# Start-up loads redistributed between the two DMA-issuing queues, the bias wait moved later, and the down projection's operand order and waits rearranged

A Trainium2 kernel in raw Bass, reviewed for correctness before it was run.

## The reference

~~~python
import numpy as np
import jax
import jax.numpy as jnp
def _softmax(x, axis=-1):
    return jax.nn.softmax(x, axis=axis)
def _gelu(x):
    return jax.nn.gelu(x, approximate=True)
def _silu(x):
    return jax.nn.silu(x)
def _sigmoid(x):
    return jax.nn.sigmoid(x)
def _layernorm(x, axis=-1, eps=1e-05):
    m = jnp.mean(x, axis=axis, keepdims=True)
    v = jnp.var(x, axis=axis, keepdims=True)
    return (x - m) / jnp.sqrt(v + eps)
def _scatter_add(tgt, idx, src, axis=0):
    return tgt.at[idx].add(src)
def _segment_sum(src, seg, n):
    return jax.ops.segment_sum(src, seg, n)
kernel_name = 'mk_xattn_ffn_d1_seqx_r4_b1a4cf'
def setup_inputs(seed: int=0):
    np.random.seed(seed)
    _w = jnp.asarray
    def _rec_inputs():
        import jax
        import jax.numpy as jnp
        _rk = jax.random.key(seed)
        x = 7.22e-05 + 1 * jax.random.normal(jax.random.fold_in(_rk, 1), (4, 512, 512), jnp.float32)
        _lenS = 512 - jax.random.randint(jax.random.fold_in(_rk, 7), (4,), 0, max(1, 512 // 4) + 1, jnp.int32)
        _lenS2 = 512 - jax.random.randint(jax.random.fold_in(_rk, 8), (4,), 0, max(1, 512 // 4) + 1, jnp.int32)
        _ctx_1024P = jax.random.normal(jax.random.fold_in(_rk, 11), (4, 16, 256), jnp.float32)
        _ctx_1024c = jax.random.dirichlet(jax.random.fold_in(_rk, 511), 0.3 * jnp.ones((16,), jnp.float32), (4, 512))
        _ctx_1024t = jnp.einsum('bsk,bkd->bsd', _ctx_1024c, _ctx_1024P)
        _ctx_1024t = _ctx_1024t * jax.lax.rsqrt(jnp.mean(jnp.square(_ctx_1024t)) + 1e-12) * 0.953939
        ctx_1024 = 2.81802e-05 + 1.00001 * (_ctx_1024t + 0.3 * jax.random.normal(jax.random.fold_in(_rk, 611), (4, 512, 256), jnp.float32))
        return (x, ctx_1024)
    x, ctx_1024 = _rec_inputs()
    def _L0_xattn_setup():
        import jax, jax.numpy as jnp
        import numpy as np
        key = jax.random.key(seed)
        ks = jax.random.split(key, 6)
        B, L, N, C, D = (8, 128, 512, 256, 128)
        return {'teacher_logits': jax.random.normal(ks[0], (B, L, N), dtype=jnp.float32), 'teacher_features': jax.random.normal(ks[1], (B, N, C), dtype=jnp.float32), 'Wq': jax.random.normal(ks[2], (D, C), dtype=jnp.float32) * (1.0 / np.sqrt(C)), 'bq': jnp.zeros((D,), dtype=jnp.float32), 'Wk': jax.random.normal(ks[3], (D, C), dtype=jnp.float32) * (1.0 / np.sqrt(C)), 'bk': jnp.zeros((D,), dtype=jnp.float32)}
    _L0_xattn_all = _L0_xattn_setup()
    _L0_xattn_in = {k: v for k, v in _L0_xattn_all.items() if k in ('Wq', 'bq', 'Wk', 'bk')}
    del _L0_xattn_all
    def _L0_ffn_setup():
        import jax, jax.numpy as jnp
        import numpy as np
        D_MODEL = 512
        D_FF = 2048
        GSIZE = 64
        ACT_BITS = 8
        QB = 2 ** (ACT_BITS - 1) - 1
        EPS = 1e-05
        def _ste(x, q):
            return x + jax.lax.stop_gradient(q - x)
        def _quant_weight_1b(w):
            scale = jnp.mean(jnp.abs(w))
            return _ste(w, jnp.sign(w) * scale)
        def _quant_act(x):
            shp = x.shape
            xg = x.reshape(shp[:-1] + (shp[-1] // GSIZE, GSIZE))
            s = jnp.clip(jnp.max(jnp.abs(xg), axis=-1, keepdims=True), EPS, None)
            q = jnp.round(jnp.clip(xg * (QB / s), -QB, QB)) * (s / QB)
            return _ste(x, q.reshape(shp))
        def _bitlinear(x, w):
            return _quant_act(x) @ _quant_weight_1b(w).T
        key = jax.random.key(seed)
        kx, k1, k2, k3 = jax.random.split(key, 4)
        x = jax.random.normal(kx, (4, 512, D_MODEL), dtype=jnp.float32)
        w1 = jax.random.normal(k1, (D_FF, D_MODEL), dtype=jnp.float32) * 0.02
        w2 = jax.random.normal(k2, (D_FF, D_MODEL), dtype=jnp.float32) * 0.02
        w3 = jax.random.normal(k3, (D_MODEL, D_FF), dtype=jnp.float32) * 0.02
        return {'x': x, 'w1': w1, 'w2': w2, 'w3': w3}
    _L0_ffn_all = _L0_ffn_setup()
    _L0_ffn_in = {k: v for k, v in _L0_ffn_all.items() if k in ('w1', 'w2', 'w3')}
    del _L0_ffn_all
    return {'x': x, 'ctx_1024': ctx_1024, 'L0_xattn_Wq': _L0_xattn_in['Wq'], 'L0_xattn_bq': _L0_xattn_in['bq'], 'L0_xattn_Wk': _L0_xattn_in['Wk'], 'L0_xattn_bk': _L0_xattn_in['bk'], 'L0_ffn_w1': _L0_ffn_in['w1'], 'L0_ffn_w2': _L0_ffn_in['w2'], 'L0_ffn_w3': _L0_ffn_in['w3']}
def reference(x, ctx_1024, L0_xattn_Wq, L0_xattn_bq, L0_xattn_Wk, L0_xattn_bk, L0_ffn_w1, L0_ffn_w2, L0_ffn_w3):
    import jax
    import jax.numpy as jnp
    def _L0_xattn_ref(teacher_logits, teacher_features, Wq, bq, Wk, bk):
        import jax, jax.numpy as jnp
        import numpy as np
        query = jnp.einsum('bnc,dc->bnd', teacher_features, Wq) + bq
        key = jnp.einsum('bnc,dc->bnd', teacher_features, Wk) + bk
        energy = jnp.einsum('bnd,bmd->bnm', query, key)
        attention = jax.nn.softmax(energy, axis=-1)
        x_m = jnp.einsum('bln,bmn->blm', teacher_logits, attention)
        return x_m
    def _L0_ffn_ref(x, w1, w2, w3):
        import jax, jax.numpy as jnp
        import numpy as np
        D_MODEL = 512
        D_FF = 2048
        GSIZE = 64
        ACT_BITS = 8
        QB = 2 ** (ACT_BITS - 1) - 1
        EPS = 1e-05
        def _ste(x, q):
            return x + jax.lax.stop_gradient(q - x)
        def _quant_weight_1b(w):
            scale = jnp.mean(jnp.abs(w))
            return _ste(w, jnp.sign(w) * scale)
        def _quant_act(x):
            shp = x.shape
            xg = x.reshape(shp[:-1] + (shp[-1] // GSIZE, GSIZE))
            s = jnp.clip(jnp.max(jnp.abs(xg), axis=-1, keepdims=True), EPS, None)
            q = jnp.round(jnp.clip(xg * (QB / s), -QB, QB)) * (s / QB)
            return _ste(x, q.reshape(shp))
        def _bitlinear(x, w):
            return _quant_act(x) @ _quant_weight_1b(w).T
        h = jax.nn.silu(_bitlinear(x, w1)) * _bitlinear(x, w2)
        return _bitlinear(h, w3)
    x = x + _L0_xattn_ref(_layernorm(x, axis=-1), ctx_1024, L0_xattn_Wq, L0_xattn_bq, L0_xattn_Wk, L0_xattn_bk)
    x = x + _L0_ffn_ref(_layernorm(x, axis=-1), L0_ffn_w1, L0_ffn_w2, L0_ffn_w3)
    return x
_drawn_inputs = setup_inputs
def setup_inputs(seed=0):
    import zlib
    import numpy as np
    out = dict(_drawn_inputs(seed))
    spreads = {'L0_xattn_bq': (0.0, 0.1), 'L0_xattn_bk': (0.0, 0.1)}
    factors = {}
    for name, (base, spread) in spreads.items():
        noise = np.random.default_rng([zlib.crc32(name.encode()), seed]).standard_normal(out[name].shape)
        drawn = base * np.exp(spread * noise) if base else spread * noise
        out[name] = jnp.asarray(drawn.astype(out[name].dtype))
    for name, factor in factors.items():
        out[name] = (out[name] * factor).astype(out[name].dtype)
    return out
~~~

## The kernel before

This version passed the check below.

~~~python
from contextlib import ExitStack
import concourse.bass as bass
from concourse import mybir
ALU = mybir.AluOpType
ACT = mybir.ActivationFunctionType
AX = mybir.AxisListType
F32 = mybir.dt.float32
F32R = mybir.dt.float32r
I8 = mybir.dt.int8
BF16 = mybir.dt.bfloat16
P = 128
GROUP = 64
QB = 127.0
EPS = 1e-5
def xattn_ffn(nc, x, ctx_in, wq, bq, wk, bk, w1, w2, w3, out):
    B, L, N = x.shape
    C = ctx_in.shape[2]
    D = wq.shape[0]
    F = w1.shape[0]
    M = N
    LT = L // P
    NT = N // P
    CT = C // P
    T = B * LT
    CH = 512
    NCH = F // CH
    KC = CH // P
    G = CH // GROUP
    FB = F // B
    FT = FB // P
    MB = M // B
    assert D == P and N == CH and FB == CH and MB == P and M == CH and NCH == 4 and LT == 4
    x_rows = x.rearrange("b (t p) n -> b p t n", p=P)
    ctx_rows = ctx_in.rearrange("b (t p) c -> b p t c", p=P)
    w1_dram = w1.rearrange("(b t p) k -> b p t k", b=B, p=P)
    w2_dram = w2.rearrange("(b t p) k -> b p t k", b=B, p=P)
    w3_dram = w3.rearrange("(b p) f -> b p f", b=B)
    out_rows = out.rearrange("b (t p) n -> (b t) p n", p=P)
    with ExitStack() as stack:
        def sb(name, shape, dt=F32, at=stack):
            return at.enter_context(nc.sbuf_tensor(name, shape, dt))
        def sem(name):
            return stack.enter_context(nc.semaphore(name))
        xs = sb("xs", [P, T, N])
        w1t = sb("w1t", [P, NT, F], F32R)
        w2t = sb("w2t", [P, NT, F], F32R)
        w3t = sb("w3t", [P, F // P, M], F32R)
        ident = sb("ident", [P, P])
        ident16 = sb("ident16", [P, P], BF16)
        mean_of_all = sb("mean_of_all", [P, P])
        abs_sums = sb("abs_sums", [P, 3, B])
        abs_sum = sb("abs_sum", [P, 3])
        scales = sb("scales", [P, 3])
        minus_half = sb("minus_half", [P, LT])
        stats = sb("stats", [P, LT, 6])
        mean_var = sb("mean_var", [P, LT, 2])
        var_eps = sb("var_eps", [P, LT])
        rstd = sb("rstd", [P, LT])
        wqk = sb("wqk", [P, 2, C])
        wqkt = sb("wqkt", [P, 2, CT, D])
        bqk = sb("bqk", [P, 2])
        ctxt = sb("ctxt", [P, CT, N])
        qkt = sb("qkt", [P, 2, N])
        nmax = sb("nmax", [P, NT])
        psum_row = sb("psum_row", [P, NT])
        inv_row = sb("inv_row", [P, NT])
        pt = sb("pt", [P, NT, N])
        xnt = sb("xnt", [P, NT, L])
        early = ExitStack()
        xn = sb("xn", [P, LT, N], at=early)
        probs = sb("probs", [P, NT, N], at=early)
        cs = sb("cs", [P, NT, C], at=early)
        w_rows = [sb(f"w_rows{i}", [P, F], at=early) for i in range(2)]
        w_sign = sb("w_sign", [P, 3, F], BF16, at=early)
        early.close()
        x1n = sb("x1n", [P, M])
        in_max = sb("in_max", [P, G])
        in_step = sb("in_step", [P, G])
        in_inv = sb("in_inv", [P, G])
        in_int = sb("in_int", [P, M], I8)
        in_deq = sb("in_deq", [P, M])
        in_hi = sb("in_hi", [P, 2, NT, P], F32R)
        in_lo = sb("in_lo", [P, 2, NT, P], F32R)
        silu = sb("silu", [P, 2, CH])
        hid_max = sb("hid_max", [P, G])
        hid_step = sb("hid_step", [P, G])
        hid_inv = sb("hid_inv", [P, G])
        hid = sb("hid", [P, 2, CH])
        hid_int = sb("hid_int", [P, CH], I8)
        hid_deq = sb("hid_deq", [P, 2, CH])
        hid_hi = sb("hid_hi", [P, 2, KC, P], F32R)
        hid_lo = sb("hid_lo", [P, 2, KC, P], F32R)
        outs = sb("outs", [P, 2, M])
        bank = [stack.enter_context(nc.psum_tensor(f"bank{i}", [P, CH], F32)) for i in range(8)]
        CTXT_BANK = [bank[0], bank[1]]
        SIGN_BANK = [bank[i] for i in (2, 5, 1, 4, 3, 2)]
        QK_BANK = [bank[7], bank[0]]
        ENERGY_BANK = [bank[6], bank[7], bank[0], bank[1]]
        VALUE_BANK = [bank[4], bank[3], bank[2], bank[5]]
        LAST_SIGN_BANK = [bank[i] for i in (2, 5, 1, 4, 6, 7)]
        LAST_VALUE_BANK = [bank[4], bank[3], bank[5], bank[4]]
        XNT_BANK = [bank[6], bank[7], bank[0], bank[1]]
        PT_BANK = [bank[4], bank[5], bank[6], bank[7]]
        UP_BANK = [[bank[0], bank[1]], [bank[2], bank[3]]]
        DOWN_BANK = [bank[4], bank[5]]
        TURN_BANK = [bank[6], bank[7]]
        ident_ready = sem("ident_ready")
        ident16_ready = sem("ident16_ready")
        consts_ready = sem("consts_ready")
        wqk_loaded = sem("wqk_loaded")
        bqk_loaded = sem("bqk_loaded")
        ctx_loaded = sem("ctx_loaded")
        x_loaded = sem("x_loaded")
        w_loaded = [sem(f"w{i + 1}_loaded") for i in range(3)]
        wqk_turned = sem("wqk_turned")
        wqkt_ready = sem("wqkt_ready")
        ctx_turned = sem("ctx_turned")
        ctxt_ready = sem("ctxt_ready")
        w_signed = sem("w_signed")
        w_turned = sem("w_turned")
        signs_ready = sem("signs_ready")
        abs_summed = sem("abs_summed")
        abs_total = sem("abs_total")
        scale_summed = sem("scale_summed")
        scales_ready = sem("scales_ready")
        qk_done = sem("qk_done")
        qkt_ready = sem("qkt_ready")
        energy_done = sem("energy_done")
        max_ready = sem("max_ready")
        exp_done = sem("exp_done")
        inv_ready = sem("inv_ready")
        probs_ready = sem("probs_ready")
        probs_turned = sem("probs_turned")
        pt_ready = sem("pt_ready")
        stats_ready = sem("stats_ready")
        mean_var_ready = sem("mean_var_ready")
        var_eps_ready = sem("var_eps_ready")
        rstd_ready = sem("rstd_ready")
        xn_ready = sem("xn_ready")
        xn_turned = sem("xn_turned")
        xnt_ready = sem("xnt_ready")
        values_done = sem("values_done")
        x1_ready = sem("x1_ready")
        up_done = sem("up_done")
        silu_done = sem("silu_done")
        hid_done = sem("hid_done")
        hid_max_done = sem("hid_max_done")
        hid_step_done = sem("hid_step_done")
        hid_inv_done = sem("hid_inv_done")
        hid_int_done = sem("hid_int_done")
        hid_deq_done = sem("hid_deq_done")
        hid_turned = sem("hid_turned")
        hid_hi_done = sem("hid_hi_done")
        hid_lo_done = sem("hid_lo_done")
        down_done = sem("down_done")
        in_stats_done = sem("in_stats_done")
        in_mean_var_done = sem("in_mean_var_done")
        in_var_eps_done = sem("in_var_eps_done")
        in_rstd_done = sem("in_rstd_done")
        x1n_done = sem("x1n_done")
        in_max_done = sem("in_max_done")
        in_step_done = sem("in_step_done")
        in_inv_done = sem("in_inv_done")
        in_int_done = sem("in_int_done")
        in_deq_done = sem("in_deq_done")
        in_turned = sem("in_turned")
        in_hi_done = sem("in_hi_done")
        in_lo_done = sem("in_lo_done")
        out_done = sem("out_done")
        out_stored = [sem(f"out_stored{i}") for i in range(2)]
        block = stack.enter_context(nc.Block())
        @block.sync
        def _(sp):
            def load_rows(b):
                if b > 0:
                    sp.wait_ge(ctx_turned, 2 * b)
                    sp.dma_start(cs[:], ctx_rows[b]).then_inc(ctx_loaded, 16)
                    sp.wait_ge(x_loaded, 16 * b)
                sp.dma_start(xs[:, LT * b:LT * b + LT, :], x_rows[b]).then_inc(x_loaded, 16)
            def load_weights(b, n):
                dst = w_rows[n % 2][:]
                if n < 2:
                    dst = dst.rearrange("p (t k) -> p t k", t=FT)
                before = 3 * b + (0, -1, 1)[n]
                if before > 0:
                    sp.wait_ge(w_signed, before)
                    sp.wait_ge(abs_summed, before)
                sp.dma_start(dst, (w1_dram, w2_dram, w3_dram)[n][b]).then_inc(w_loaded[n], 16)
            sp.dma_start(wqk[:, 0, :], wq).then_inc(wqk_loaded, 16)
            sp.dma_start(wqk[:, 1, :], wk).then_inc(wqk_loaded, 16)
            load_rows(0)
            load_weights(0, 0)
            load_weights(0, 1)
            for b in range(1, B):
                load_rows(b)
                load_weights(b - 1, 2)
                load_weights(b, 1)
                load_weights(b, 0)
            load_weights(B - 1, 2)
            def store(i, first):
                for s in range(2):
                    if s == 0 and not first:
                        sp.wait_ge(out_stored[1], 16 * i)
                    sp.wait_ge(out_done, 2 * i + s + 1)
                    sp.dma_start(out_rows[2 * i + s], outs[:, s, :]).then_inc(out_stored[s], 16)
            store(0, True)
            with sp.Fori(1, T // 2) as i:
                store(i, False)
            for s in range(2):
                sp.wait_ge(out_stored[s], 16 * (T // 2))
        @block.gpsimd
        def _(pool):
            nc.gpsimd.memset(ident[:], 0.0).then_inc(ident_ready, 1)
            pool.wait_ge(ident_ready, 1)
            nc.gpsimd.affine_select(out=ident[:], in_=ident[:], compare_op=ALU.not_equal, fill=1.0, base=0,
                                    pattern=[[-1, P]], channel_multiplier=1).then_inc(ident_ready, 1)
            pool.wait_ge(ident_ready, 2)
            nc.gpsimd.tensor_copy(ident16[:], ident[:]).then_inc(ident16_ready, 1)
            nc.gpsimd.memset(mean_of_all[:], 1.0 / (F * M)).then_inc(consts_ready, 1)
            nc.gpsimd.memset(minus_half[:], -0.5).then_inc(consts_ready, 1)
            pool.wait_ge(consts_ready, 2)
            with pool.Fori(0, B) as b:
                pool.wait_ge(var_eps_ready, b + 1)
                nc.gpsimd.tensor_tensor(rstd[:], var_eps[:], minus_half[:], ALU.pow).then_inc(rstd_ready, 1)
            with pool.Fori(0, T) as t:
                pool.wait_ge(in_var_eps_done, t + 1)
                nc.gpsimd.tensor_tensor(rstd[:, 0:1], var_eps[:, 0:1], minus_half[:, 0:1],
                                        ALU.pow).then_inc(in_rstd_done, 1)
        @block.tensor
        def _(pe):
            def turn_weights(b, n, banks=SIGN_BANK):
                which, j = n // 2, n % 2
                dst = banks[n][:].bitcast(BF16)
                if j == 0:
                    pe.wait_ge(w_signed, 3 * b + n // 2 + 1)
                for i in range(2 * FT):
                    if which == 2:
                        col = (8 * j + i) * P
                    else:
                        col = (i % FT) * M + (2 * j + i // FT) * P
                    mm = nc.tensor.transpose(dst[:, i * P:(i + 1) * P], w_sign[:, which, col:col + P], ident16[:])
                mm.then_inc(w_turned, 1)
            def values(b, lt, banks):
                for nt in range(NT):
                    if lt == 0:
                        pe.wait_ge(pt_ready, 4 * b - 3 + nt)
                    mm = nc.tensor.matmul(banks[lt][:], xnt[:, nt, lt * P:(lt + 1) * P], pt[:, nt, :],
                                          start=(nt == 0), stop=(nt == NT - 1))
                mm.then_inc(values_done, 1)
            def attention(b, first):
                if not first:
                    pe.wait_ge(xnt_ready, 4 * b)
                pe.wait_ge(ctx_loaded, 16 * b + 16)
                for c in range(CT):
                    for nt in range(NT):
                        mm = nc.tensor.transpose(CTXT_BANK[c][:, nt * P:(nt + 1) * P],
                                                 cs[:, nt, c * P:(c + 1) * P], ident[:])
                    mm.then_inc(ctx_turned, 1)
                if not first:
                    values(b, 0, VALUE_BANK)
                pe.wait_ge(ctxt_ready, 2 * b + 2)
                for i in range(2):
                    for c in range(CT):
                        mm = nc.tensor.matmul(QK_BANK[i][:], wqkt[:, i, c, :], ctxt[:, c, :],
                                              start=(c == 0), stop=(c == CT - 1))
                    mm.then_inc(qk_done, 1)
                if not first:
                    pe.wait_ge(signs_ready, 6 * b - 6)
                    turn_weights(b - 1, 0)
                    values(b, 1, VALUE_BANK)
                    turn_weights(b - 1, 1)
                    turn_weights(b - 1, 2)
                pe.wait_ge(qkt_ready, 2 * b + 2)
                for mt in range(NT):
                    if mt == 3 and not first:
                        pe.wait_ge(signs_ready, 6 * b - 3)
                    nc.tensor.matmul(ENERGY_BANK[mt][:], qkt[:, 0, mt * P:(mt + 1) * P], qkt[:, 1, :],
                                     start=True, stop=True).then_inc(energy_done, 1)
                if not first:
                    pe.wait_ge(x1_ready, 4 * b - 3)
                    turn_weights(b - 1, 3)
                    values(b, 2, VALUE_BANK)
                    pe.wait_ge(x1_ready, 4 * b - 2)
                    turn_weights(b - 1, 4)
                    values(b, 3, VALUE_BANK)
                    pe.wait_ge(x1_ready, 4 * b - 1)
                    turn_weights(b - 1, 5)
                pe.wait_ge(xn_ready, 4 * b + 4)
                for nt in range(NT):
                    pe.wait_ge(exp_done, 4 * b + nt + 1)
                    for lt in range(LT):
                        mm = nc.tensor.transpose(XNT_BANK[nt][:, lt * P:(lt + 1) * P],
                                                 xn[:, lt, nt * P:(nt + 1) * P], ident[:])
                    mm.then_inc(xn_turned, 1)
                pe.wait_ge(probs_ready, 4 * b + 4)
                for nt in range(NT):
                    if nt == 0 and not first:
                        pe.wait_ge(signs_ready, 6 * b - 2)
                    if nt == 1 and not first:
                        pe.wait_ge(x1_ready, 4 * b)
                    if nt >= 2:
                        pe.wait_ge(xnt_ready, 4 * b + nt - 1)
                    for mt in range(NT):
                        mm = nc.tensor.transpose(PT_BANK[nt][:, mt * P:(mt + 1) * P],
                                                 probs[:, mt, nt * P:(nt + 1) * P], ident[:])
                    mm.then_inc(probs_turned, 1)
            def turn_input(t, slot, n):
                pe.wait_ge(in_deq_done, t + 1)
                for k in range(NT):
                    mm = nc.tensor.transpose(TURN_BANK[n % 2][:, k * P:(k + 1) * P],
                                             in_deq[:, k * P:(k + 1) * P], ident[:])
                mm.then_inc(in_turned, 1)
            def up(i, s, first):
                slot = s // 4
                if s % 4 == 0:
                    pe.wait_ge(in_lo_done, 2 * i + slot + 1)
                if not first or s >= 2:
                    pe.wait_ge(hid_done, 8 * i + s - 1)
                for k in range(NT):
                    if k == NT // 2 and not (first and s < 2):
                        turn_hidden(8 * i + s - 2, (s - 2) % 8, first)
                    for part in (in_hi, in_lo):
                        for y, w in ((0, w1t), (1, w2t)):
                            mm = nc.tensor.matmul(UP_BANK[s % 2][y][:], part[:, slot, k, :],
                                                  w[:, k, (s % 4) * CH:(s % 4 + 1) * CH],
                                                  start=(k == 0 and part is in_hi),
                                                  stop=(k == NT - 1 and part is in_lo))
                mm.then_inc(up_done, 1)
            def turn_hidden(c, s, first):
                pe.wait_ge(hid_deq_done, c + 1)
                if s % 4 == 2:
                    pe.wait_ge(hid_lo_done, c)
                if first and s == 0:
                    pe.wait_ge(signs_ready, 6 * B)
                n = 5 * (s // 4) + (3, 4, 6, 7)[s % 4]
                for k in range(KC):
                    mm = nc.tensor.transpose(TURN_BANK[n % 2][:, k * P:(k + 1) * P],
                                             hid_deq[:, s % 2, k * P:(k + 1) * P], ident[:])
                mm.then_inc(hid_turned, 1)
            def down(c, s, tile, first):
                pe.wait_ge(hid_lo_done, c + 1)
                if s == 0 and first:
                    pe.wait_ge(x1_ready, T)
                elif s % 4 == 0 and not first:
                    pe.wait_ge(out_done, tile - 1)
                n = 0
                for k in range(KC):
                    for part in (hid_hi, hid_lo):
                        mm = nc.tensor.matmul(DOWN_BANK[s // 4][:], part[:, s % 2, k, :],
                                              w3t[:, (s % 4) * KC + k, :],
                                              start=(s % 4 == 0 and n == 0),
                                              stop=(s % 4 == 3 and n == 2 * KC - 1))
                        n += 1
                mm.then_inc(down_done, 1)
            def pair(i, first):
                for s in range(8):
                    c = 8 * i + s
                    if s % 4 == 0 and not (first and s == 0):
                        turn_input(2 * i + s // 4, s // 4, 5 * (s // 4))
                    if not first or s >= 3:
                        down(c - 3, (s - 3) % 8, 2 * i + (s - 3) // 4, first)
                    if first and s == 1:
                        pe.wait_ge(abs_total, 1)
                        pe.wait_ge(consts_ready, 2)
                        nc.tensor.matmul(TURN_BANK[1][:, 0:3], mean_of_all[:], abs_sum[:],
                                         start=True, stop=True).then_inc(scale_summed, 1)
                        turn_weights(B - 1, 4, LAST_SIGN_BANK)
                        values(B, 3, LAST_VALUE_BANK)
                        pe.wait_ge(scales_ready, 1)
                        turn_weights(B - 1, 5, LAST_SIGN_BANK)
                        pe.wait_ge(x1_ready, T - 2)
                    up(i, s, first)
            pe.wait_ge(ident_ready, 2)
            pe.wait_ge(wqk_loaded, 32)
            for i in range(2):
                for c in range(CT):
                    mm = nc.tensor.transpose(bank[7][:, (CT * i + c) * P:(CT * i + c + 1) * P],
                                             wqk[:, i, c * P:(c + 1) * P], ident[:])
            mm.then_inc(wqk_turned, 1)
            pe.wait_ge(wqkt_ready, 1)
            attention(0, True)
            pe.wait_ge(ident16_ready, 1)
            with pe.Fori(1, B) as b:
                attention(b, False)
            pe.wait_ge(xnt_ready, T)
            values(B, 0, LAST_VALUE_BANK)
            pe.wait_ge(signs_ready, 6 * B - 6)
            turn_weights(B - 1, 0, LAST_SIGN_BANK)
            values(B, 1, LAST_VALUE_BANK)
            turn_weights(B - 1, 1, LAST_SIGN_BANK)
            turn_weights(B - 1, 2, LAST_SIGN_BANK)
            turn_input(0, 0, 0)
            pe.wait_ge(x1_ready, T - 3)
            turn_weights(B - 1, 3, LAST_SIGN_BANK)
            pe.wait_ge(signs_ready, 6 * B - 4)
            values(B, 2, LAST_VALUE_BANK)
            pe.wait_ge(signs_ready, 6 * B - 2)
            pair(0, True)
            with pe.Fori(1, T // 2) as i:
                pair(i, False)
            last = NCH * T
            turn_hidden(last - 2, 6, False)
            down(last - 3, 5, T - 1, False)
            down(last - 2, 6, T - 1, False)
            turn_hidden(last - 1, 7, False)
            down(last - 1, 7, T - 1, False)
        @block.scalar
        def _(act):
            def take_signs(b, n):
                act.wait_ge(w_loaded[n], 16 * b + 16)
                nc.scalar.activation(w_sign[:, n, :], w_rows[n % 2][:], ACT.Sign).then_inc(w_signed, 1)
            def store_signs(b, n, banks=SIGN_BANK):
                which, j = n // 2, n % 2
                act.wait_ge(w_turned, 6 * b + n + 1)
                src = banks[n][:].bitcast(BF16)
                if which == 2:
                    dst = w3t[:, 8 * j:8 * j + 8, bass.ds(MB * b, MB)]
                    src = src.rearrange("p (i m) -> p i m", i=8)
                else:
                    dst = (w1t, w2t)[which][:, 2 * j:2 * j + 2, bass.ds(FB * b, FB)]
                    src = src.rearrange("p (k f) -> p k f", k=2)
                nc.scalar.copy(dst, src).then_inc(signs_ready, 1)
            def attention(b, first):
                for c in range(CT):
                    act.wait_ge(ctx_turned, 2 * b + c + 1)
                    if not first:
                        act.wait_ge(qk_done, 2 * b)
                    nc.scalar.copy(ctxt[:, c, :], CTXT_BANK[c][:]).then_inc(ctxt_ready, 1)
                if not first:
                    take_signs(b - 1, 0)
                for i in range(2):
                    act.wait_ge(qk_done, 2 * b + i + 1)
                    if not first:
                        act.wait_ge(energy_done, 4 * b)
                    nc.scalar.activation(qkt[:, i, :], QK_BANK[i][:], ACT.Identity,
                                         bias=bqk[:, i:i + 1]).then_inc(qkt_ready, 1)
                if not first:
                    store_signs(b - 1, 0)
                    take_signs(b - 1, 1)
                    for n in range(1, 3):
                        store_signs(b - 1, n)
                    take_signs(b - 1, 2)
                for mt in range(NT):
                    act.wait_ge(max_ready, 4 * b + mt + 1)
                    if not first:
                        act.wait_ge(probs_turned, 4 * b)
                    nc.scalar.activation(probs[:, mt, :], ENERGY_BANK[mt][:], ACT.Exp, bias=nmax[:, mt:mt + 1],
                                         accum_out=psum_row[:, mt:mt + 1]).then_inc(exp_done, 1)
                if not first:
                    for n in range(3, 6):
                        store_signs(b - 1, n)
                for nt in range(NT):
                    act.wait_ge(probs_turned, 4 * b + nt + 1)
                    if not first:
                        act.wait_ge(values_done, 4 * b)
                    nc.scalar.copy(pt[:, nt, :], PT_BANK[nt][:]).then_inc(pt_ready, 1)
            def split_input(t, slot, n):
                act.wait_ge(in_turned, t + 1)
                nc.scalar.copy(in_hi[:, slot], TURN_BANK[n % 2][:].rearrange("p (k r) -> p k r", k=NT)
                               ).then_inc(in_hi_done, 1)
            def silu_chunk(c, s, first):
                act.wait_ge(up_done, c + 1)
                if not first:
                    act.wait_ge(hid_done, c - 1)
                nc.scalar.activation(silu[:, s % 2, :], UP_BANK[s % 2][0][:], ACT.Silu,
                                     scale=scales[:, 0:1]).then_inc(silu_done, 1)
            def split_hidden(c, s, first):
                act.wait_ge(hid_turned, c + 1)
                if not first:
                    act.wait_ge(down_done, c - 1)
                n = 5 * (s // 4) + (3, 4, 6, 7)[s % 4]
                nc.scalar.copy(hid_hi[:, s % 2], TURN_BANK[n % 2][:].rearrange("p (k r) -> p k r", k=KC)
                               ).then_inc(hid_hi_done, 1)
            def pair(i, first):
                for s in range(8):
                    c = 8 * i + s
                    if s % 4 == 0 and not (first and s == 0):
                        split_input(2 * i + s // 4, s // 4, 5 * (s // 4))
                    if not first or s >= 1:
                        silu_chunk(c - 1, (s - 1) % 8, first and s < 3)
                    if first and s == 1:
                        store_signs(B - 1, 4, LAST_SIGN_BANK)
                        store_signs(B - 1, 5, LAST_SIGN_BANK)
                    if not first or s >= 2:
                        split_hidden(c - 2, (s - 2) % 8, first and s < 4)
            act.dma_start(cs[:], ctx_rows[0]).then_inc(ctx_loaded, 16)
            act.dma_start(bqk[:, 0:1], bq.rearrange("(d o) -> d o", o=1)).then_inc(bqk_loaded, 16)
            act.dma_start(bqk[:, 1:2], bk.rearrange("(d o) -> d o", o=1)).then_inc(bqk_loaded, 16)
            act.wait_ge(wqk_turned, 1)
            nc.scalar.copy(wqkt[:], bank[7][:].rearrange("p (i c d) -> p i c d", i=2, c=CT)).then_inc(wqkt_ready, 1)
            act.wait_ge(bqk_loaded, 32)
            attention(0, True)
            with act.Fori(1, B) as b:
                attention(b, False)
            take_signs(B - 1, 0)
            store_signs(B - 1, 0, LAST_SIGN_BANK)
            take_signs(B - 1, 1)
            store_signs(B - 1, 1, LAST_SIGN_BANK)
            store_signs(B - 1, 2, LAST_SIGN_BANK)
            split_input(0, 0, 0)
            store_signs(B - 1, 3, LAST_SIGN_BANK)
            take_signs(B - 1, 2)
            act.wait_ge(scales_ready, 1)
            pair(0, True)
            with act.Fori(1, T // 2) as i:
                pair(i, False)
            last = NCH * T
            silu_chunk(last - 1, 7, False)
            split_hidden(last - 2, 6, False)
            split_hidden(last - 1, 7, False)
        @block.vector
        def _(dve):
            def add_values(b, lt, banks=VALUE_BANK):
                dve.wait_ge(values_done, 4 * b - 3 + lt)
                row = xs[:, bass.ds(LT * b - LT + lt, 1), :].rearrange("p o n -> p (o n)")
                nc.vector.tensor_tensor(row, banks[lt][:], row, ALU.add).then_inc(x1_ready, 1)
            def sum_abs(b, n):
                dve.wait_ge(w_loaded[n], 16 * b + 16)
                nc.vector.tensor_reduce(abs_sums[:, n, bass.ds(b, 1)], w_rows[n % 2][:], AX.X, ALU.add,
                                        apply_absolute_value=True).then_inc(abs_summed, 1)
            def attention(b, first):
                dve.wait_ge(x_loaded, 16 * b + 16)
                for lt in range(LT):
                    row = xs[:, bass.ds(LT * b + lt, 1), :].rearrange("p o n -> p (o n)")
                    nc.vector.bn_stats(stats[:, lt, :], row).then_inc(stats_ready, 1)
                dve.wait_ge(stats_ready, 4 * b + 4)
                if not first:
                    sum_abs(b - 1, 0)
                for lt in range(LT):
                    nc.vector.bn_aggr(mean_var[:, lt, :], stats[:, lt, :]).then_inc(mean_var_ready, 1)
                dve.wait_ge(mean_var_ready, 4 * b + 4)
                nc.vector.tensor_scalar(var_eps[:], mean_var[:, :, 1], EPS, None, ALU.add).then_inc(var_eps_ready, 1)
                if not first:
                    add_values(b, 0)
                dve.wait_ge(rstd_ready, b + 1)
                if not first:
                    dve.wait_ge(xn_turned, 4 * b)
                for lt in range(LT):
                    row = xs[:, bass.ds(LT * b + lt, 1), :].rearrange("p o n -> p (o n)")
                    nc.vector.tensor_scalar(xn[:, lt, :], row, mean_var[:, lt, 0:1], rstd[:, lt:lt + 1],
                                            ALU.subtract, ALU.mult).then_inc(xn_ready, 1)
                if not first:
                    sum_abs(b - 1, 1)
                    add_values(b, 1)
                for mt in range(NT):
                    dve.wait_ge(energy_done, 4 * b + mt + 1)
                    nc.vector.tensor_reduce(nmax[:, mt:mt + 1], ENERGY_BANK[mt][:], AX.X, ALU.max,
                                            negate=True).then_inc(max_ready, 1)
                for mt in range(NT):
                    dve.wait_ge(exp_done, 4 * b + mt + 1)
                    nc.vector.reciprocal(inv_row[:, mt:mt + 1], psum_row[:, mt:mt + 1]).then_inc(inv_ready, 1)
                    dve.wait_ge(inv_ready, 4 * b + mt + 1)
                    nc.vector.tensor_scalar(probs[:, mt, :], probs[:, mt, :], inv_row[:, mt:mt + 1], None,
                                            ALU.mult).then_inc(probs_ready, 1)
                if not first:
                    sum_abs(b - 1, 2)
                    add_values(b, 2)
                    add_values(b, 3)
                for nt in range(NT):
                    dve.wait_ge(xn_turned, 4 * b + nt + 1)
                    nc.vector.tensor_copy(xnt[:, nt, :], XNT_BANK[nt][:]).then_inc(xnt_ready, 1)
            def input_stats(t):
                row = xs[:, bass.ds(t, 1), :].rearrange("p o n -> p (o n)")
                nc.vector.bn_stats(stats[:, 0, :], row).then_inc(in_stats_done, 1)
            def input_mean(t):
                nc.vector.bn_aggr(mean_var[:, 0, :], stats[:, 0, :]).then_inc(in_mean_var_done, 1)
                dve.wait_ge(in_mean_var_done, t + 1)
                nc.vector.tensor_scalar(var_eps[:, 0:1], mean_var[:, 0, 1:2], EPS, None,
                                        ALU.add).then_inc(in_var_eps_done, 1)
            def input_norm(t):
                row = xs[:, bass.ds(t, 1), :].rearrange("p o n -> p (o n)")
                dve.wait_ge(in_rstd_done, t + 1)
                nc.vector.tensor_scalar(x1n[:], row, mean_var[:, 0, 0:1], rstd[:, 0:1],
                                        ALU.subtract, ALU.mult).then_inc(x1n_done, 1)
                dve.wait_ge(x1n_done, t + 1)
                nc.vector.tensor_reduce(in_max[:], x1n[:].rearrange("p (g k) -> p g k", k=GROUP), AX.X, ALU.max,
                                        apply_absolute_value=True).then_inc(in_max_done, 1)
            def input_step(t):
                dve.wait_ge(in_max_done, t + 1)
                nc.vector.tensor_scalar(in_step[:], in_max[:], EPS, 1.0 / QB, ALU.max,
                                        ALU.mult).then_inc(in_step_done, 1)
                dve.wait_ge(in_step_done, t + 1)
                nc.vector.reciprocal(in_inv[:], in_step[:]).then_inc(in_inv_done, 1)
            def input_quant(t, first):
                dve.wait_ge(in_inv_done, t + 1)
                nc.vector.tensor_tensor(in_int[:].rearrange("p (g k) -> p g k", k=GROUP),
                                        x1n[:].rearrange("p (g k) -> p g k", k=GROUP),
                                        in_inv[:].unsqueeze(2).to_broadcast([P, G, GROUP]),
                                        ALU.mult).then_inc(in_int_done, 1)
                dve.wait_ge(in_int_done, t + 1)
                if not first:
                    dve.wait_ge(in_turned, t)
                nc.vector.tensor_tensor(in_deq[:].rearrange("p (g k) -> p g k", k=GROUP),
                                        in_int[:].rearrange("p (g k) -> p g k", k=GROUP),
                                        in_step[:].unsqueeze(2).to_broadcast([P, G, GROUP]),
                                        ALU.mult).then_inc(in_deq_done, 1)
            def split_input(t, slot, n):
                dve.wait_ge(in_hi_done, t + 1)
                nc.vector.tensor_tensor(in_lo[:, slot], TURN_BANK[n % 2][:].rearrange("p (k r) -> p k r", k=NT),
                                        in_hi[:, slot].bitcast(F32), ALU.subtract).then_inc(in_lo_done, 1)
            def hidden(c, s):
                dve.wait_ge(silu_done, c + 1)
                nc.vector.scalar_tensor_tensor(hid[:, s % 2, :], UP_BANK[s % 2][1][:], scales[:, 1:2],
                                               silu[:, s % 2, :], ALU.mult, ALU.mult).then_inc(hid_done, 1)
            def quantise(c, s, first):
                grouped = hid[:, s % 2, :].rearrange("p (g k) -> p g k", k=GROUP)
                dve.wait_ge(hid_done, c + 1)
                nc.vector.tensor_reduce(hid_max[:], grouped, AX.X, ALU.max,
                                        apply_absolute_value=True).then_inc(hid_max_done, 1)
                dve.wait_ge(hid_max_done, c + 1)
                nc.vector.tensor_scalar(hid_step[:], hid_max[:], EPS, 1.0 / QB, ALU.max,
                                        ALU.mult).then_inc(hid_step_done, 1)
                dve.wait_ge(hid_step_done, c + 1)
                nc.vector.reciprocal(hid_inv[:], hid_step[:]).then_inc(hid_inv_done, 1)
                dve.wait_ge(hid_inv_done, c + 1)
                nc.vector.tensor_tensor(hid_int[:].rearrange("p (g k) -> p g k", k=GROUP), grouped,
                                        hid_inv[:].unsqueeze(2).to_broadcast([P, G, GROUP]),
                                        ALU.mult).then_inc(hid_int_done, 1)
                dve.wait_ge(hid_int_done, c + 1)
                if not first:
                    dve.wait_ge(hid_turned, c - 1)
                nc.vector.tensor_tensor(hid_deq[:, s % 2, :].rearrange("p (g k) -> p g k", k=GROUP),
                                        hid_int[:].rearrange("p (g k) -> p g k", k=GROUP),
                                        hid_step[:].unsqueeze(2).to_broadcast([P, G, GROUP]),
                                        ALU.mult).then_inc(hid_deq_done, 1)
            def split_hidden(c, s):
                n = 5 * (s // 4) + (3, 4, 6, 7)[s % 4]
                dve.wait_ge(hid_hi_done, c + 1)
                nc.vector.tensor_tensor(hid_lo[:, s % 2], TURN_BANK[n % 2][:].rearrange("p (k r) -> p k r", k=KC),
                                        hid_hi[:, s % 2].bitcast(F32), ALU.subtract).then_inc(hid_lo_done, 1)
            def add_out(t, slot, i):
                dve.wait_ge(down_done, NCH * (t + 1))
                if i is not None:
                    dve.wait_ge(out_stored[0], 16 * i)
                row = xs[:, bass.ds(t, 1), :].rearrange("p o n -> p (o n)")
                nc.vector.scalar_tensor_tensor(outs[:, slot, :], DOWN_BANK[slot][:], scales[:, 2:3], row,
                                               ALU.mult, ALU.add).then_inc(out_done, 1)
            def pair(i, first, last):
                for s in range(8):
                    c, t = 8 * i + s, 2 * i + s // 4
                    prepare = not (last and s >= 4)
                    if s % 4 == 0 and not (first and s == 0):
                        split_input(t, s // 4, 5 * (s // 4))
                    if not first or s >= 1:
                        hidden(c - 1, (s - 1) % 8)
                    if prepare and s % 4 == 1:
                        input_mean(t + 1)
                    if not first or s >= 1:
                        quantise(c - 1, (s - 1) % 8, first and s < 3)
                    if first and s == 1:
                        add_values(B, 3, LAST_VALUE_BANK)
                    if not first or s >= 2:
                        split_hidden(c - 2, (s - 2) % 8)
                    if prepare and s % 4 == 0:
                        input_stats(t + 1)
                        dve.wait_ge(in_stats_done, t + 2)
                    if prepare and s % 4 == 1:
                        input_norm(t + 1)
                    if prepare and s % 4 == 2:
                        input_step(t + 1)
                        input_quant(t + 1, False)
                    if s == 3 and not first:
                        add_out(t - 1, 1, i)
                    if s == 7:
                        add_out(t - 1, 0, None if first else i)
            attention(0, True)
            with dve.Fori(1, B) as b:
                attention(b, False)
            input_stats(0)
            dve.wait_ge(in_stats_done, 1)
            input_mean(0)
            sum_abs(B - 1, 0)
            input_norm(0)
            input_step(0)
            add_values(B, 0, LAST_VALUE_BANK)
            input_quant(0, True)
            sum_abs(B - 1, 1)
            add_values(B, 1, LAST_VALUE_BANK)
            split_input(0, 0, 0)
            sum_abs(B - 1, 2)
            dve.wait_ge(abs_summed, 3 * B)
            nc.vector.tensor_reduce(abs_sum[:], abs_sums[:], AX.X, ALU.add).then_inc(abs_total, 1)
            add_values(B, 2, LAST_VALUE_BANK)
            dve.wait_ge(scale_summed, 1)
            nc.vector.tensor_copy(scales[:], TURN_BANK[1][:, 0:3]).then_inc(scales_ready, 1)
            dve.wait_ge(scales_ready, 1)
            pair(0, True, False)
            with dve.Fori(1, T // 2 - 1) as i:
                pair(i, False, False)
            pair(T // 2 - 1, False, True)
            last = NCH * T
            hidden(last - 1, 7)
            split_hidden(last - 2, 6)
            quantise(last - 1, 7, False)
            split_hidden(last - 1, 7)
            add_out(T - 1, 1, T // 2)
_INS = ['x', 'ctx_1024', 'L0_xattn_Wq', 'L0_xattn_bq', 'L0_xattn_Wk', 'L0_xattn_bk',
        'L0_ffn_w1', 'L0_ffn_w2', 'L0_ffn_w3']
_OUTS = [((4, 512, 512), 'float32')]
def kernel(**inputs):
    import numpy as _np
    import concourse.bacc as _bacc
    from concourse import mybir as _mybir
    from concourse.bass_utils import run_bass_kernel_spmd as _run
    nc = _bacc.Bacc("TRN2", target_bir_lowering=False, num_devices=1)
    arrays, args = {}, []
    for name in _INS:
        a = _np.ascontiguousarray(inputs[name])
        arrays[f"in_{name}_dram"] = a
        args.append(nc.dram_tensor(f"in_{name}_dram", a.shape, _mybir.dt.from_np(a.dtype), kind="ExternalInput").ap())
    for i, (shape, dtype) in enumerate(_OUTS):
        dt = _mybir.dt.from_np(_np.dtype(dtype))
        args.append(nc.dram_tensor(f"out_{i}_dram", shape, dt, kind="ExternalOutput").ap())
    xattn_ffn(nc, *args)
    r = _run(nc, [arrays], core_ids=[0])
    got = tuple(r.results[0][f"out_{i}_dram"] for i in range(len(_OUTS)))
    return got[0]
~~~

## The change

The version shortens two waits on the critical path. At start-up the context rows go out on the sync queue and the key weights on the scalar queue, and ScalarE waits for the biases only just before the first use of them. In the down projection, TensorE runs all four high-part matmuls as soon as ScalarE has written `hid_hi`. It waits for VectorE's `hid_lo` only before the four low-part matmuls, so the residual subtraction overlaps matrix work.

~~~diff
--- before.py
+++ after.py
@@ -186,9 +186,9 @@
                     sp.wait_ge(w_signed, before)
                     sp.wait_ge(abs_summed, before)
                 sp.dma_start(dst, (w1_dram, w2_dram, w3_dram)[n][b]).then_inc(w_loaded[n], 16)
             sp.dma_start(wqk[:, 0, :], wq).then_inc(wqk_loaded, 16)
-            sp.dma_start(wqk[:, 1, :], wk).then_inc(wqk_loaded, 16)
+            sp.dma_start(cs[:], ctx_rows[0]).then_inc(ctx_loaded, 16)
             load_rows(0)
             load_weights(0, 0)
             load_weights(0, 1)
             for b in range(1, B):
@@ -337,16 +337,18 @@
                     mm = nc.tensor.transpose(TURN_BANK[n % 2][:, k * P:(k + 1) * P],
                                              hid_deq[:, s % 2, k * P:(k + 1) * P], ident[:])
                 mm.then_inc(hid_turned, 1)
             def down(c, s, tile, first):
-                pe.wait_ge(hid_lo_done, c + 1)
+                pe.wait_ge(hid_hi_done, c + 1)
                 if s == 0 and first:
                     pe.wait_ge(x1_ready, T)
                 elif s % 4 == 0 and not first:
                     pe.wait_ge(out_done, tile - 1)
                 n = 0
-                for k in range(KC):
-                    for part in (hid_hi, hid_lo):
+                for part in (hid_hi, hid_lo):
+                    if part is hid_lo:
+                        pe.wait_ge(hid_lo_done, c + 1)
+                    for k in range(KC):
                         mm = nc.tensor.matmul(DOWN_BANK[s // 4][:], part[:, s % 2, k, :],
                                               w3t[:, (s % 4) * KC + k, :],
                                               start=(s % 4 == 0 and n == 0),
                                               stop=(s % 4 == 3 and n == 2 * KC - 1))
@@ -425,9 +427,11 @@
                     act.wait_ge(ctx_turned, 2 * b + c + 1)
                     if not first:
                         act.wait_ge(qk_done, 2 * b)
                     nc.scalar.copy(ctxt[:, c, :], CTXT_BANK[c][:]).then_inc(ctxt_ready, 1)
-                if not first:
+                if first:
+                    act.wait_ge(bqk_loaded, 32)
+                else:
                     take_signs(b - 1, 0)
                 for i in range(2):
                     act.wait_ge(qk_done, 2 * b + i + 1)
                     if not first:
@@ -482,14 +486,13 @@
                         store_signs(B - 1, 4, LAST_SIGN_BANK)
                         store_signs(B - 1, 5, LAST_SIGN_BANK)
                     if not first or s >= 2:
                         split_hidden(c - 2, (s - 2) % 8, first and s < 4)
-            act.dma_start(cs[:], ctx_rows[0]).then_inc(ctx_loaded, 16)
+            act.dma_start(wqk[:, 1, :], wk).then_inc(wqk_loaded, 16)
             act.dma_start(bqk[:, 0:1], bq.rearrange("(d o) -> d o", o=1)).then_inc(bqk_loaded, 16)
             act.dma_start(bqk[:, 1:2], bk.rearrange("(d o) -> d o", o=1)).then_inc(bqk_loaded, 16)
             act.wait_ge(wqk_turned, 1)
             nc.scalar.copy(wqkt[:], bank[7][:].rearrange("p (i c d) -> p i c d", i=2, c=CT)).then_inc(wqkt_ready, 1)
-            act.wait_ge(bqk_loaded, 32)
             attention(0, True)
             with act.Fori(1, B) as b:
                 attention(b, False)
             take_signs(B - 1, 0)
~~~

## The check

The check is the build for the chip, then a run in the instruction-level simulator with its race detector on. The run must end, and the outputs must be finite and agree with the reference within bounds. The ways it can end:

A. it passes
B. a data race: two accesses to the same memory (SBUF, PSUM or DRAM) that nothing orders, a PSUM bank conflict among them
C. a semaphore race: a wait that different increments can meet, or an increment or clear that is not ordered with a wait and can change what the wait sees
D. deadlock or hang: instructions wait on each other for ever, whether the build finds the cycle, the simulator stops, or the run times out
E. NaN or inf turns up in an output or on the way
F. wrong values: finite, but they differ from the reference by more than the check allows
G. a read of memory that was never written or still holds another tile's data, or an access out of bounds
H. the build refuses the kernel: no space, an operand or instruction that the hardware rules do not allow, or a check of the builder such as low-precision accumulation
I. the chip stops the program with an error

## The review, before the run

**Down projection operands.** ScalarE writes `hid_hi[:, s % 2]` and increments `hid_hi_done` once per chunk. `pe.wait_ge(hid_hi_done, c + 1)` therefore covers chunk c before the high matmuls. VectorE writes `hid_lo`, and `pe.wait_ge(hid_lo_done, c + 1)` now stands inside the `part` loop, ahead of the first low matmul. Both counters have one in-order producer and reach 64, so neither wait can be met by the wrong increment.

**Reuse of the two split slots.** ScalarE overwrites a `hid_hi` slot after `act.wait_ge(down_done, c - 1)`, which means `down(c-2)` has finished. `down_done` still sits on the last low matmul. VectorE overwrites `hid_lo` only after `hid_hi_done >= c + 1`, so it inherits that order. VectorE and TensorE may now read `hid_hi` together, and both are reads.

**TURN_BANK, the place deserving least trust.** The old leading `hid_lo_done` wait also protected banks 6 and 7 from the next transpose. In steady state the turns alternate banks, so `turn_hidden(c-2)` reuses the bank of `turn_hidden(c-4)` and needs `hid_lo_done >= c-3`. `down(c-3)`, which precedes `up(c)`, still waits for `c-2`.
- At s=4, `turn_input` reuses the bank of `c-4`; `down(c-4)` in the previous step waited for `c-3`. The hidden turn that follows reuses the bank of `c-3` and needs `c-2`, given by `down(c-3)` and by the explicit `s % 4 == 2` wait.
- At s=0, `turn_input` with n=0 uses bank 6, last used by n=8 two turns earlier and covered the same way.
- In the first pair, `turn_input(1)` reuses bank 7 from hidden chunk 0; `down(0)` at s=3 waited for 1.
- In the tail, chunks 61 and 62 have n=9 and n=11, both bank 7. `turn_hidden(last - 2, 6)` waits explicitly for `hid_lo_done >= 62`.

The moved wait still precedes every later transpose. Only four matmuls into bank 4 or 5 run ahead of it.

**DOWN_BANK.** The first write to bank 4 waits for `x1_ready` at T. Bank 5 was last read by `add_values(B, 2)`, which that same count covers. Later tiles keep `out_done >= tile - 1`. `w3t` is complete because the first `turn_hidden` waited for `signs_ready` at 6B.

**Accumulation.** `n` runs 0..3 over high and 4..7 over low. `start` falls on chunk 0, high, k=0, and `stop` on chunk 3, low, k=3. The Trainium skill's "PSUM — Partial Sum Buffer" says a clearing matmul affects only its own bank. The `up` groups and transposes interleaved here use banks 0–3 and 6–7, so the open sum survives.

**Start-up semaphores.** `wqk_loaded` now receives 16 from a sync DMA and 16 from a scalar DMA, unordered. Its only wait is for 32, the full total, so no partial count can release it. The Trainium skill's "DMA: Bandwidth & Descriptors" names the danger as a wait that a later DMA's increments can fill early, which cannot happen here. `ctx_loaded` now comes only from sync; load b waits for `ctx_turned >= 2 * b`, after TensorE consumed load b−1.

**Bias.** `act.wait_ge(bqk_loaded, 32)` precedes the first `ACT.Identity` activation, the first reader of `bqk`. Later trips follow in program order.

**Deadlock.** ScalarE issues its three loads before `act.wait_ge(wqk_turned, 1)`, and sync has no wait before the loads the first transposes need. In `down`, the high wait is weaker than the old one and the low wait is the old one later, so no new cycle appears.

**Aliased early buffers.** `cs`, `w_rows` and `w_sign` share space with later tensors. Their last readers and the later first writers are unchanged, and no new writer was added.

**Numerics and build.** Only fp32 summation order changes in the final projection, after all quantisation. Shapes and dtypes are unchanged, and the scalar queue already issued plain loads.

A 94%, B 2%, C 1.5%, D 0.5%, E 0.2%, F 0.7%, G 0.3%, H 0.7%, I 0.1%.

Forecast: A

## The result

The version passed the check.

## Which parts matter

Each of these was run through the same check:

- the change without its part at lines 190 to 190 (from `sp.dma_start(wqk[:, 1, :], wk).then_inc(wqk_loaded, 16)`) of the kernel before: failed with a data race ("RaceCondition: Single-core race (core 0) / WRITE(wqk) without proper synchronization with prior op WRITE(wqk) that updates wqk_loaded to 32, but this WRITE only waited on wqk_loaded >= 0. Both are SDMA packets (numbered per (queue, engine) ring, over the whole run, in the order their producers registered them): prior is packets on HWDGE queue of Activation (qActDynamicHW) engines 0,1,2,3,4,5,6,7,8,9,10,11,12,13,14,15 (#0 on engine 0); current is packets on HWDGE queue of SP (qSPDynamicHW) engines 0,1,2,3,4,5,6,7,8,9,10,11,12,13,14,15 (#1 on engine 0): di")
- the change without its part at lines 341 to 341 (from `pe.wait_ge(hid_lo_done, c + 1)`) of the kernel before: passed the check
- the change without its part at lines 486 to 486 (from `act.dma_start(cs[:], ctx_rows[0]).then_inc(ctx_loaded, 16)`) of the kernel before: failed with a data race ("RaceCondition: Single-core race (core 0) / WRITE(cs) without proper synchronization with prior op WRITE(cs) that updates ctx_loaded to 16, but this WRITE only waited on ctx_loaded >= 0. Both are SDMA packets (numbered per (queue, engine) ring, over the whole run, in the order their producers registered them): prior is packets on HWDGE queue of Activation (qActDynamicHW) engines 0,1,2,3,4,5,6,7,8,9,10,11,12,13,14,15 (#0 on engine 0); current is packets on HWDGE queue of SP (qSPDynamicHW) engines 0,1,2,3,4,5,6,7,8,9,10,11,12,13,14,15 (#1 on engine 0): diff")

## Why

The diff contains two independent edits and one paired edit, and each keeps its accesses ordered.

**Start-up loads.** Sync now issues `sp.dma_start(cs[:], ctx_rows[0]).then_inc(ctx_loaded, 16)`, and ScalarE issues `act.dma_start(wqk[:, 1, :], wk).then_inc(wqk_loaded, 16)`. The two writers of `wqk` fill different halves, so they need no order between them. Their only reader waits on `pe.wait_ge(wqk_loaded, 32)`, the full total, so one completed load cannot release it.

The next write of `cs` is held by `sp.wait_ge(ctx_turned, 2 * b)`. That count follows TensorE's transposes, which themselves waited for `ctx_loaded`.

The runs decide that these two lines must move together:
- Without the part at line 190, both queues write `wqk[:, 1, :]`, and the run failed with a data race on `wqk`.
- Without the part at line 486, both queues write `cs`, and the run failed with a data race on `cs`.

In both messages the later write "only waited on" a count of 0. Each half-swap also leaves one load out. By count, the first leaves `ctx_loaded` at 0 where TensorE's first wait on it needs 16, and the second leaves `wqk_loaded` at 16 against the wait for 32. Neither run got as far as showing that stall.

**High and low matmuls.** ScalarE raises `hid_hi_done` once per chunk, so `pe.wait_ge(hid_hi_done, c + 1)` covers `hid_hi[:, s % 2]`. `pe.wait_ge(hid_lo_done, c + 1)` stands before the first low matmul.

The run without the part at line 341 keeps the old leading wait and passed. VectorE's `split_hidden` waits for `hid_hi_done` before writing `hid_lo`, so that older wait implies the new one. The early start is therefore a matter of timing, not of correctness.

`down_done` still rides on the last matmul of both parts. ScalarE's `act.wait_ge(down_done, c - 1)` therefore still means that chunk c-2 has been read from both `hid_hi` and `hid_lo`.

**Turn banks.** VectorE reads bank 6 or 7 to form `hid_lo`, and later transposes overwrite it. At s=4, `turn_input` takes bank 7 (n=5), last filled by the turn of the pair's chunk 0 (n=3). `down` at s=3 waited for that chunk's `hid_lo_done`. At s=0, `turn_input` takes bank 6, last filled by n=8, and `down` at the previous s=7 covers it. The moved wait remains inside `down`, so it still precedes these writes.

Dropping it would leave low matmuls, such as those of the pair's chunk 0, unordered with VectorE's write (not run). The bank reuse by `turn_input` at s=4 and s=0 also stands behind `pe.wait_ge(in_deq_done, t + 1)`, because VectorE's program puts that `input_quant` after the `split_hidden` in question.

**Accumulation.** `n` still counts 0 to 7, so `start` and `stop` fall on the first and last matmul whichever loop is outside. Tying them to `k` alone would restart or end the group twice in a chunk (not run).

**Bias.** The wait for 32 now precedes the first `ACT.Identity`, the first reader of `bqk`. Removing the old wait without adding the new one would leave that read unordered (not run).

The evidence does not show the loop interchange or the bias move left out separately, nor any time gained.

## On a chip

No run on a chip is shown, so the pass leaves open any time gained and the exact float32r rounding. The Trainium skill, "DMA: Bandwidth & Descriptors", says that the issuing queues share the same 16 DMA engines, so splitting loads between queues mainly saves issue time.

## The review in hindsight

The forecast was right. The deciding step was to see that "The old leading `hid_lo_done` wait also protected banks 6 and 7 from the next transpose" and then to follow the bank reuse through s=0, s=4, the first pair and the tail. The start-up paragraph was also sound, because it closed the two-queue load with the wait for the full 32.

There is one small gap. The general statement that `turn_hidden(c-2)` reuses the bank of `turn_hidden(c-4)` does not hold at s=0, s=1, s=4 and s=5. At s=0 and s=4 the previous user of the bank is the hidden turn of `c-3`, which the review says for s=4 and which the explicit `s % 4 == 2` wait orders. At s=1 and s=5 it is the input transpose: n=12 follows n=0 on bank 6, and n=7 follows n=5 on bank 7. These last two cases are ordered by `pe.wait_ge(in_lo_done, 2 * i + slot + 1)` in `up`, which the review did not quote. The change does not touch that line, so the conclusion stands.

The review also did not say that the two start-up edits are inseparable; the runs show it.

## What to carry to other kernels

When loads are swapped between queues, check that each buffer region keeps exactly one unordered writer and that each wait asks for the full total where the loads on its semaphore are unordered; here either half of the swap alone was a data race. When a wait is moved later, list everything it protected, including the bank that the producer was still reading, and find which line now covers each. If a weaker wait replaces a stronger one, check whether the stronger one implied it: the run that kept the old wait passed too.
